# Later running-sum adds in the attention turns, and PE warm-up matmuls ahead of the two expert phases

A Trainium2 kernel in raw Bass, reviewed for correctness before it was run.

## The reference

~~~python
import numpy as np
import jax
import jax.numpy as jnp
def _softmax(x, axis=-1):
    return jax.nn.softmax(x, axis=axis)
def _gelu(x):
    return jax.nn.gelu(x, approximate=True)
def _silu(x):
    return jax.nn.silu(x)
def _sigmoid(x):
    return jax.nn.sigmoid(x)
def _layernorm(x, axis=-1, eps=1e-05):
    m = jnp.mean(x, axis=axis, keepdims=True)
    v = jnp.var(x, axis=axis, keepdims=True)
    return (x - m) / jnp.sqrt(v + eps)
def _scatter_add(tgt, idx, src, axis=0):
    return tgt.at[idx].add(src)
def _segment_sum(src, seg, n):
    return jax.ops.segment_sum(src, seg, n)
kernel_name = 'mk_seq_postln_d2_jaxref_r8_462d90'
def setup_inputs(seed: int=0):
    np.random.seed(seed)
    _w = jnp.asarray
    def _L0_attn_setup():
        import math
        import jax, jax.numpy as jnp
        import numpy as np
        HEADS = 16
        DIM_HEAD = 64
        NUM_NULL_KV = 2
        ATTN_SCALE = 8.0
        LN_EPS = 1e-05
        def _alibi_slopes(heads):
            start = 2.0 ** (-2.0 ** (-(math.log2(heads) - 3.0)))
            return np.array([start * start ** i for i in range(heads)], dtype=np.float32)
        def _l2norm(t):
            return t / jnp.maximum(jnp.linalg.norm(t, axis=-1, keepdims=True), 1e-12)
        key = jax.random.key(seed)
        ks = jax.random.split(key, 5)
        b, n, dim = (4, 256, 128)
        return {'x': jax.random.normal(ks[0], (b, n, dim), dtype=jnp.float32), 'gamma': jnp.ones((dim,), dtype=jnp.float32), 'w_q': jax.random.normal(ks[1], (dim, HEADS * DIM_HEAD), dtype=jnp.float32) * 0.02, 'w_kv': jax.random.normal(ks[2], (dim, 2 * HEADS * DIM_HEAD), dtype=jnp.float32) * 0.02, 'null_kv': jax.random.normal(ks[3], (HEADS, 2 * NUM_NULL_KV, DIM_HEAD), dtype=jnp.float32), 'q_scale': jnp.ones((DIM_HEAD,), dtype=jnp.float32), 'k_scale': jnp.ones((DIM_HEAD,), dtype=jnp.float32), 'w_out': jax.random.normal(ks[4], (HEADS * DIM_HEAD, dim), dtype=jnp.float32) * 0.02}
    _L0_attn_in = _L0_attn_setup()
    def _L0_ffn_setup():
        import jax, jax.numpy as jnp
        import numpy as np
        S, B, H, I, E = (64, 2, 128, 352, 8)
        key = jax.random.key(seed)
        ks = jax.random.split(key, 5)
        return {'hidden_states': jax.random.normal(ks[0], (S, B, H), dtype=jnp.float32), 'router_w': jax.random.normal(ks[1], (E, H), dtype=jnp.float32) * 0.02, 'gate_w': jax.random.normal(ks[2], (E, I, H), dtype=jnp.float32) * 0.02, 'up_w': jax.random.normal(ks[3], (E, I, H), dtype=jnp.float32) * 0.02, 'down_w': jax.random.normal(ks[4], (E, H, I), dtype=jnp.float32) * 0.02}
    _L0_ffn_in = _L0_ffn_setup()
    def _L1_attn_setup():
        import jax, jax.numpy as jnp
        import numpy as np
        import math
        EMBED_DIM = 128
        NUM_HEADS = 16
        HEAD_DIM = EMBED_DIM // NUM_HEADS
        T, N = (128, 8)
        key = jax.random.key(seed)
        k1, k2, k3, k4 = jax.random.split(key, 4)
        scale = 0.02
        x = jax.random.normal(k1, (T, N, EMBED_DIM), dtype=jnp.float32)
        q_weight = jax.random.normal(k2, (EMBED_DIM, NUM_HEADS, HEAD_DIM), dtype=jnp.float32) * scale
        v_weight = jax.random.normal(k3, (EMBED_DIM, NUM_HEADS, HEAD_DIM), dtype=jnp.float32) * scale
        out_w = jax.random.normal(k4, (EMBED_DIM, EMBED_DIM), dtype=jnp.float32) * scale
        out_b = jnp.zeros((EMBED_DIM,), dtype=jnp.float32)
        return {'x': x, 'q_weight': q_weight, 'v_weight': v_weight, 'out_w': out_w, 'out_b': out_b}
    _L1_attn_in = _L1_attn_setup()
    def _L1_ffn_setup():
        import jax, jax.numpy as jnp
        import numpy as np
        B, S, D = (2, 256, 128)
        I = 64
        E = 16
        TOP_K = 2
        def _mlp(x, wg, wu, wd):
            return jnp.einsum('bsi,id->bsd', jax.nn.silu(x @ wg) * (x @ wu), wd)
        key = jax.random.key(seed)
        ks = jax.random.split(key, 10)
        sc_d = 1.0 / np.sqrt(D)
        sc_i = 1.0 / np.sqrt(I)
        return {'x': jax.random.normal(ks[0], (B, S, D), dtype=jnp.float32), 'gate_w': jax.random.normal(ks[1], (D, E), dtype=jnp.float32) * sc_d, 'gate_b': jnp.zeros((E,), dtype=jnp.float32), 'shared_wg': jax.random.normal(ks[2], (D, I), dtype=jnp.float32) * sc_d, 'shared_wu': jax.random.normal(ks[3], (D, I), dtype=jnp.float32) * sc_d, 'shared_wd': jax.random.normal(ks[4], (I, D), dtype=jnp.float32) * sc_i, 'experts_wg': jax.random.normal(ks[5], (E, D, I), dtype=jnp.float32) * sc_d, 'experts_wu': jax.random.normal(ks[6], (E, D, I), dtype=jnp.float32) * sc_d, 'experts_wd': jax.random.normal(ks[7], (E, I, D), dtype=jnp.float32) * sc_i}
    _L1_ffn_in = _L1_ffn_setup()
    _d = {'L0_attn_x': _L0_attn_in['x'], 'L0_attn_gamma': _L0_attn_in['gamma'], 'L0_attn_w_q': _L0_attn_in['w_q'], 'L0_attn_w_kv': _L0_attn_in['w_kv'], 'L0_attn_null_kv': _L0_attn_in['null_kv'], 'L0_attn_q_scale': _L0_attn_in['q_scale'], 'L0_attn_k_scale': _L0_attn_in['k_scale'], 'L0_attn_w_out': _L0_attn_in['w_out'], 'L0_ffn_router_w': _L0_ffn_in['router_w'], 'L0_ffn_gate_w': _L0_ffn_in['gate_w'], 'L0_ffn_up_w': _L0_ffn_in['up_w'], 'L0_ffn_down_w': _L0_ffn_in['down_w'], 'L1_attn_q_weight': _L1_attn_in['q_weight'], 'L1_attn_v_weight': _L1_attn_in['v_weight'], 'L1_attn_out_w': _L1_attn_in['out_w'], 'L1_attn_out_b': _L1_attn_in['out_b'], 'L1_ffn_gate_w': _L1_ffn_in['gate_w'], 'L1_ffn_gate_b': _L1_ffn_in['gate_b'], 'L1_ffn_shared_wg': _L1_ffn_in['shared_wg'], 'L1_ffn_shared_wu': _L1_ffn_in['shared_wu'], 'L1_ffn_shared_wd': _L1_ffn_in['shared_wd'], 'L1_ffn_experts_wg': _L1_ffn_in['experts_wg'], 'L1_ffn_experts_wu': _L1_ffn_in['experts_wu'], 'L1_ffn_experts_wd': _L1_ffn_in['experts_wd']}
    _x0 = _d['L0_attn_x']
    _d['L0_attn_x'] = jax.random.normal(jax.random.fold_in(jax.random.key(seed), 1), (4, 1024, 128), dtype=_x0.dtype)
    del _x0
    return _d
def reference(L0_attn_x, L0_attn_gamma, L0_attn_w_q, L0_attn_w_kv, L0_attn_null_kv, L0_attn_q_scale, L0_attn_k_scale, L0_attn_w_out, L0_ffn_router_w, L0_ffn_gate_w, L0_ffn_up_w, L0_ffn_down_w, L1_attn_q_weight, L1_attn_v_weight, L1_attn_out_w, L1_attn_out_b, L1_ffn_gate_w, L1_ffn_gate_b, L1_ffn_shared_wg, L1_ffn_shared_wu, L1_ffn_shared_wd, L1_ffn_experts_wg, L1_ffn_experts_wu, L1_ffn_experts_wd):
    def _L0_attn_ref(x, gamma, w_q, w_kv, null_kv, q_scale, k_scale, w_out):
        import math
        import jax, jax.numpy as jnp
        import numpy as np
        HEADS = 16
        DIM_HEAD = 64
        NUM_NULL_KV = 2
        ATTN_SCALE = 8.0
        LN_EPS = 1e-05
        def _alibi_slopes(heads):
            start = 2.0 ** (-2.0 ** (-(math.log2(heads) - 3.0)))
            return np.array([start * start ** i for i in range(heads)], dtype=np.float32)
        def _l2norm(t):
            return t / jnp.maximum(jnp.linalg.norm(t, axis=-1, keepdims=True), 1e-12)
        b, n, dim = x.shape
        mu = jnp.mean(x, axis=-1, keepdims=True)
        var = jnp.mean(jnp.square(x - mu), axis=-1, keepdims=True)
        xn = (x - mu) * jax.lax.rsqrt(var + LN_EPS) * gamma
        q = (xn @ w_q).reshape(b, n, HEADS, DIM_HEAD).transpose(0, 2, 1, 3)
        kv = xn @ w_kv
        k, v = jnp.split(kv, 2, axis=-1)
        k = k.reshape(b, n, HEADS, DIM_HEAD).transpose(0, 2, 1, 3)
        v = v.reshape(b, n, HEADS, DIM_HEAD).transpose(0, 2, 1, 3)
        nkv = null_kv.reshape(HEADS, NUM_NULL_KV, 2, DIM_HEAD)
        nk = jnp.broadcast_to(nkv[:, :, 0][None], (b, HEADS, NUM_NULL_KV, DIM_HEAD))
        nv = jnp.broadcast_to(nkv[:, :, 1][None], (b, HEADS, NUM_NULL_KV, DIM_HEAD))
        k = jnp.concatenate([nk, k], axis=2)
        v = jnp.concatenate([nv, v], axis=2)
        q = _l2norm(q) * q_scale
        k = _l2norm(k) * k_scale
        sim = jnp.einsum('bhid,bhjd->bhij', q, k) * ATTN_SCALE
        j = n + NUM_NULL_KV
        rows = jnp.arange(n)
        cols = jnp.arange(j)
        dist = -jnp.abs(cols[None, :] - (rows[:, None] + NUM_NULL_KV)).astype(sim.dtype)
        slopes = jnp.asarray(_alibi_slopes(HEADS))
        sim = sim + dist[None, None] * slopes[None, :, None, None]
        causal_mask = cols[None, :] > rows[:, None] + NUM_NULL_KV
        neg = -jnp.finfo(sim.dtype).max
        sim = jnp.where(causal_mask[None, None], neg, sim)
        attn = jax.nn.softmax(sim, axis=-1)
        out = jnp.einsum('bhij,bhjd->bhid', attn, v)
        out = out.transpose(0, 2, 1, 3).reshape(b, n, HEADS * DIM_HEAD)
        return out @ w_out
    def _L0_ffn_ref(hidden_states, router_w, gate_w, up_w, down_w):
        import jax, jax.numpy as jnp
        import numpy as np
        S, B, H, I, E = (64, 2, 128, 352, 8)
        router_logits = jnp.einsum('sbh,eh->sbe', hidden_states, router_w)
        routing_indices = jnp.argmax(router_logits, axis=-1)
        out = jnp.zeros_like(hidden_states)
        for e in range(E):
            mask = (routing_indices == e)[..., None]
            xe = jnp.where(mask, hidden_states, 0.0)
            g = jnp.einsum('sbh,ih->sbi', xe, gate_w[e])
            u = jnp.einsum('sbh,ih->sbi', xe, up_w[e])
            ye = jnp.einsum('sbi,hi->sbh', jax.nn.silu(g) * u, down_w[e])
            out = out + jnp.where(mask, ye, 0.0)
        return out
    def _L1_attn_ref(x, q_weight, v_weight, out_w, out_b):
        import jax, jax.numpy as jnp
        import numpy as np
        import math
        EMBED_DIM = 128
        NUM_HEADS = 16
        HEAD_DIM = EMBED_DIM // NUM_HEADS
        T, N = (128, 8)
        head_dim = q_weight.shape[-1]
        inv_sqrt_d = 1.0 / math.sqrt(head_dim)
        q = jnp.einsum('tbm,mhd->tbhd', x, q_weight)
        k = q
        q_sq = jnp.einsum('tbhd,tbhd->tbh', q, q)
        k_sq = jnp.einsum('sbhd,sbhd->sbh', k, k)
        qk = jnp.einsum('tbhd,sbhd->tsbh', q, k)
        squared_dist = q_sq[:, None] + k_sq[None, :] - 2.0 * qk
        attn_logits = -squared_dist * inv_sqrt_d
        attn_weights = jax.nn.softmax(attn_logits, axis=1)
        A = jnp.einsum('mhd,nhd->hmn', q_weight, q_weight) * inv_sqrt_d
        XA = jnp.einsum('tbm,hmn->tbhn', x, A)
        PXA = jnp.einsum('tsbh,sbhm->tbhm', attn_weights, XA)
        Tn, Bn = (x.shape[0], x.shape[1])
        PXAV = jnp.einsum('tbhm,mhd->tbhd', PXA, v_weight).reshape(Tn, Bn, -1)
        return PXAV @ out_w.T + out_b
    def _L1_ffn_ref(x, gate_w, gate_b, shared_wg, shared_wu, shared_wd, experts_wg, experts_wu, experts_wd):
        import jax, jax.numpy as jnp
        import numpy as np
        B, S, D = (2, 256, 128)
        I = 64
        E = 16
        TOP_K = 2
        def _mlp(x, wg, wu, wd):
            return jnp.einsum('bsi,id->bsd', jax.nn.silu(x @ wg) * (x @ wu), wd)
        router_logits = jax.nn.sigmoid(x @ gate_w + gate_b)
        expert_values, expert_indices = jax.lax.top_k(router_logits, k=TOP_K)
        expert_values = expert_values / jnp.sum(expert_values, axis=-1, keepdims=True)
        hg = jnp.einsum('bsd,edi->bsei', x, experts_wg)
        hu = jnp.einsum('bsd,edi->bsei', x, experts_wu)
        all_outputs = jnp.einsum('bsei,eid->bsed', jax.nn.silu(hg) * hu, experts_wd)
        selected = jnp.take_along_axis(all_outputs, expert_indices[..., None], axis=2)
        expert_weighted = jnp.sum(expert_values[..., None] * selected, axis=2)
        return x + _mlp(x, shared_wg, shared_wu, shared_wd) + expert_weighted
    x = L0_attn_x
    x = _layernorm(x + _L0_attn_ref(x, L0_attn_gamma, L0_attn_w_q, L0_attn_w_kv, L0_attn_null_kv, L0_attn_q_scale, L0_attn_k_scale, L0_attn_w_out), axis=-1)
    x = _layernorm(x + _L0_ffn_ref(x, L0_ffn_router_w, L0_ffn_gate_w, L0_ffn_up_w, L0_ffn_down_w), axis=-1)
    x = _layernorm(x + _L1_attn_ref(x, L1_attn_q_weight, L1_attn_v_weight, L1_attn_out_w, L1_attn_out_b), axis=-1)
    x = _layernorm(x + _L1_ffn_ref(x, L1_ffn_gate_w, L1_ffn_gate_b, L1_ffn_shared_wg, L1_ffn_shared_wu, L1_ffn_shared_wd, L1_ffn_experts_wg, L1_ffn_experts_wu, L1_ffn_experts_wd), axis=-1)
    return x
_drawn_inputs = setup_inputs
def setup_inputs(seed=0):
    import zlib
    import numpy as np
    out = dict(_drawn_inputs(seed))
    spreads = {'L0_attn_gamma': (1.0, 0.2),
     'L0_attn_q_scale': (1.0, 0.6),
     'L0_attn_k_scale': (1.0, 0.6),
     'L1_attn_out_b': (0.0, 0.1),
     'L1_ffn_gate_b': (0.0, 0.1)}
    factors = {'L1_attn_q_weight': 8.0, 'L1_attn_v_weight': 8.0, 'L1_attn_out_w': 8.0}
    for name, (base, spread) in spreads.items():
        noise = np.random.default_rng([zlib.crc32(name.encode()), seed]).standard_normal(out[name].shape)
        drawn = base * np.exp(spread * noise) if base else spread * noise
        out[name] = jnp.asarray(drawn.astype(out[name].dtype))
    for name, factor in factors.items():
        out[name] = (out[name] * factor).astype(out[name].dtype)
    return out
~~~

## The kernel before

This version passed the check below.

Parts that the change does not touch are left out, as marked.

~~~python
from contextlib import ExitStack
import numpy as np
import concourse.bass as bass
from concourse import mybir
F32 = mybir.dt.float32
BF16 = mybir.dt.bfloat16
I32 = mybir.dt.int32
U32 = mybir.dt.uint32
ALU = mybir.AluOpType
ACT = mybir.ActivationFunctionType
AX = mybir.AxisListType
P = 128
NB, SEQ, D = 4, 1024, 128
TT = SEQ // P
H, DH = 16, 64
NNULL = 2
HG = 4
NG = H // HG
TURNS = NB * NG
KW = HG * DH
NKEY = SEQ + NNULL
NKT = (NKEY + P - 1) // P
Q0 = [max(0, P * j - NNULL) for j in range(NKT)]
NQ = [SEQ - q for q in Q0]
GROUP = 17
RANKS = DH - 3
ATT_SCALE = 8.0
CEN = SEQ // 2
LIFT = 40.0
EPS = 1e-5
CREDIT = 1
# ... lines 32 to 34 left out
CH = NB * P
# ... lines 36 to 39 left out
ZR = 19
GAP = TURNS * ZR * P - E0 * NB * SEQ
PAIRS = [(t, s) for t in range(NB) for s in range(t + 1, NB)]
# ... lines 43 to 50 left out
FLAT = tuple(g for g in range(NG) if width(HG * g) >= 2 * P)
BLOCKS = [[SEQ // width(HG * g + h) if g in FLAT else 1 for h in range(HG)] for g in range(NG)]
KEYS = NKT * max(sum(n) for n in BLOCKS)
TAB = KEYS + TT * HG
def constants():
# ... lines 56 to 90 left out
    rank = np.concatenate([np.tile(E0 - np.arange(E0), NB), np.tile(E1 - np.arange(E1), NB)])
# ... lines 92 to 100 left out
def build(nc, a, out):
    ctx = ExitStack()
    with ctx:
        def sb(name, shape, dt=F32, scope=ctx):
            return scope.enter_context(nc.sbuf_tensor(name, shape, dt))
        def ps(name, shape, dt=F32, scope=ctx):
            return scope.enter_context(nc.psum_tensor(name, shape, dt))
        X = sb("X", [P, TT, NB, D])
        idf = sb("idf", [P, P])
        idb = sb("idb", [P, P], BF16)
        rank = sb("rank", [P, NB * (E0 + E1)])
# ... lines 112 to 117 left out
        st_zy = ctx.enter_context(nc.semaphore("st_zy"))
        st_z, zero_ok = ctx.enter_context(nc.semaphore("st_z")), ctx.enter_context(nc.semaphore("zero_ok"))
        def chunk(t, c):
            return t[:, bass.ds(c, 1), :, :].rearrange("p a b d -> p (a b) d")
        class Norm:
            def __init__(self, name, slots=1, since=0):
                s = lambda n: ctx.enter_context(nc.semaphore(f"{name}_{n}"))
# ... lines 125 to 176 left out
        NBLK = 40
        FULL = NB * SEQ
        xg = nc.dram_tensor("xg", (E0 * FULL + GAP, D), F32).ap()
        yg = nc.dram_tensor("yg", (E0 * FULL + GAP, D), F32).ap()
# ... lines 181 to 185 left out
        ld_r, put = ctx.enter_context(nc.semaphore("ld_r")), ctx.enter_context(nc.semaphore("put"))
# ... lines 187 to 199 left out
        with ExitStack() as sc:
            def s1(name):
                spent.append(nc.alloc_semaphore(name))
# ... lines 203 to 206 left out
            GK = sb("GK", [P, NKEY], BF16, sc)
            E = sb("E", [P, TT, 2, 2, DH], BF16, sc)
# ... lines 209 to 221 left out
            xnt = nc.dram_tensor("xnt", (P, NB, TT, P), F32).ap()
# ... lines 223 to 232 left out
            R = sb("R", [P, TT, 2 * HG, 3], BF16, sc)
            RT = sb("RT", [6 * HG, SEQ], BF16, sc)
            GQ = sb("GQ", [P, 2, 2, SEQ], BF16, sc)
            QT = sb("QT", [P, 2, 2, SEQ], F32, sc)
            KT = sb("KT", [P, 2, 2, NKEY], F32, sc)
            V = sb("V", [P, 2, NKT, KW], F32, sc)
# ... lines 239 to 241 left out
            OT = sb("OT", [P, 2, SEQ], F32, sc)
            rden = sb("rden", [P, 2, 4, 4], F32, sc)
            part = sb("part", [P, 2, 2, 4, D], F32, sc)
            xtr = sb("xtr", [P, CH], F32, sc)
            flat = xtr[:, 0:4 * 4 * 3 * HG].rearrange("p (a n) -> p a n", a=4)
            warmed = xtr[:, CH - 1:CH]
            rtop = sb("rtop", [P, 2, NB], F32, sc)
            req, rkey = sb("req", [P, NB, E0], F32, sc), sb("rkey", [P, NB, E0], F32, sc)
            rhot = sb("rhot", [P, NB, E0], BF16, sc)
            rspot = sb("rspot", [P, 2, NB, E0], F32, sc)
            S = [ps(f"S{i}", [P, SEQ], F32, sc) for i in range(2)]
            O = ps("O", [P, SEQ], F32, sc)
            W = [ps(f"W{i}", [P, 512], F32, sc) for i in range(2)]
# ... lines 255 to 270 left out
            HALF_AT = {NG * (b + 1) + 1 + g: (TT // NB * b + g, b, NB * g) for b in range(NB - 1) for g in range(TT // NB)}
            STEPS = 2 * NKT
            PAST_OUT, PAST_ADD, PAST_SUM = 12, 16, 2
            def probs(p, jt):
                return Psum[:, p] if jt == 0 else Pr[(jt - 1) % 4][:]
            AT = {"P00": "0b", "P01": "0b", "P02": "1b", "P03": "2a", "N0": "3b", "T0": "4b", "V3": "4b", "P10": "5a", "P11": "5b",
# ... lines 277 to 279 left out
            BANK = dict(zip(AT, (0, 1, 1, 0, 0, 0, 1, 1, 0, 1, 0, 1, 0, 0, 1, 0, 1, 1, 0, 0, 1, 0, 1, 0, 1, 0, 0, 1, 0, 0, 1)))
            PROJ = (("P00", "P01", "P02", "P03"), ("P10", "P11", "P12", "P13"))
            NORMS, TURNED, EDGE, ROOTS = ("N0", "N1"), ("T0", "T1"), ("E0", "E1"), ("R0", "R1")
            VALS = ("V0", "V1", "V2", "V3")
            SPREAD = (("S00", "S01", "S02", "S03"), ("S10", "S11", "S12", "S13"))
            PAIR_BEFORE = {"P03": (1, 1), "N0": (1, 2), "T0": (1, 3), "V3": (1, 3), "R0": (0, 1), "S00": (0, 2), "S01": (0, 2),
                           "S02": (0, 3), "S03": (0, 3)}
            PREP_BEFORE = (("T1", "E0", ("R0", None), ("S00", "S01")), ("P00", "P02", ("P03", None), ("N0", None)))
# ... lines 288 to 302 left out
            AHEAD = 4
            AT_LAPS = {6: (2, 3), 8: (4, 5), 9: (6, 7)}
            DVE_LAPS = {4: (2, 3), 6: (4, 5), 8: (6, 7)}
            ACT_LAPS = {7: (2, 3), 8: (4, 5), 10: (6, 7)}
            def half_of(h):
                return X[:, 4 * (h % 2):4 * (h % 2) + 4, h // 2, :]
            xns0 = [xn[:], Psum[:, 1, 0, 0:CH].rearrange("p (b d) -> p b d", b=NB)]
            def bcast(ap, shape):
                return ap.broadcast_to(shape)
            block = sc.enter_context(nc.Block())
            @block.sync
            def _(sp):
# ... lines 315 to 325 left out
                load_batch(0)
                sp.dma_start(idf[:], a["c_idf"]).then_inc(ld_f, 16)
                sp.dma_start(gam[:], a["gamma"]).then_inc(ld_f, 16)
                load_weights(0, 0)
# ... lines 330 to 367 left out
            LDC, LDW = 16 * 11, 16 * 6
            @block.tensor
            def _(pe):
# ... lines 371 to 404 left out
                def norms_turned(n, c, alone):
# ... lines 406 to 408 left out
                    for u in range(4):
                        last = nc.tensor.transpose(W[BANK[k]][:, u * P:(u + 1) * P], rows_n[:, u * P:(u + 1) * P], idf[:])
                    last.then_inc(prep_mm, 1)
                def vals(n, r, j, alone):
# ... lines 413 to 444 left out
                def route_rows(n):
# ... lines 446 to 448 left out
                    for u in range(NB):
                        last = nc.tensor.transpose(W[BANK["XR"]][:, u * P:(u + 1) * P], X[:, first_tile + u, b, :], idf[:])
                    last.then_inc(prep_mm, 1)
                def route_logits(n):
# ... lines 453 to 553 left out
                def masses_turned(t, p, ahead):
# ... lines 555 to 562 left out
                    for u in range(4):
                        last = nc.tensor.transpose(W[1][:, u * P:(u + 1) * P], rows_d[:, u * P:(u + 1) * P], idf[:])
                    last.then_inc(out_mm, 1)
                def outputs(t, r, lap, p, half_, ahead):
# ... lines 567 to 615 left out
                def turned(h):
# ... lines 617 to 619 left out
                    for b in range(NB):
                        last = nc.tensor.transpose(S[h % 2][:, b * P:(b + 1) * P], xns0[h % 2][:, b, :], idf[:])
                    last.then_inc(xnt_mm, 1)
                pe.wait_ge(ld_f, 32)
                turned(0)
                turned(1)
                for s in range(STEPS + 1):
                    prepare(0, 0, 0, f"{s}a", True)
                    prepare(0, 0, 0, f"{s}b", True)
                    if s == 2:
                        pe.wait_ge(ld_c, LDC)
                        pe.wait_ge(ld_w, LDW)
                        pe.wait_ge(null_k, 1)
                        nc.tensor.transpose(O[:, 0:H * NNULL], nk2[:].rearrange("p a d -> p (a d)"), idf[0:H * NNULL, 0:H * NNULL]).then_inc(null_t, 1)
                        nc.tensor.matmul(S[0][:, 0:D], w1q[:, 0, :], w1v[:], start=True, stop=True).then_inc(g_mm, 1)
                        pe.wait_ge(lim_ok, 3)
# ... lines 636 to 652 left out
            def _(act):
# ... lines 654 to 741 left out
                def settled(h):
# ... lines 743 to 746 left out
                    else:
                        to = xnst[:, h % 2]
                        if h >= AHEAD + 2:
                            act.wait_ge(st_xn[h % 2], 16 * ((h - AHEAD) // 2))
                    nc.scalar.activation(to, S[h % 2][:, 0:CH].rearrange("p (b n) -> p b n", b=NB), ACT.Copy,
                                         scale=gam[:, 0:1]).then_inc(xnt_ok, 1)
                act.wait_ge(consts, 1)
# ... lines 754 to 778 left out
            def _(dve):
# ... lines 780 to 949 left out
                    dve.wait_ge(rh_ok, m + 2)
                    dve.sem_inc(prep_ev[BANK["XK"]], 1)
                    dve.wait_ge(rq_ok, m + 1)
                    with nc.allow_low_precision("row numbers"):
                        nc.vector.tensor_reduce(place[:, first_tile:first_tile + NB, b], rspot[:, 1], AX.X, ALU.add).then_inc(rd_ok, 1)
                def masses_out(t, p):
                    dve.wait_ge(out_mm, formed(t, p, 0))
                    hold(dve)
                    nc.vector.tensor_copy(rows_d[:], W[0][:]).then_inc(out_ev[0], 1)
                def shares_out(t, p):
                    dve.wait_ge(out_mm, formed(t, p, 1))
                    hold(dve)
                    nc.vector.reciprocal(rden[:, p], W[1][:].rearrange("p (u j x) -> p u j x", u=4, j=4)[:, :, :, 0]).then_inc(out_ev[1], 1)
                def outputs_out(t, p, half_):
                    for hh in range(2):
                        dve.wait_ge(out_mm, formed(t, p, 2 + 2 * half_ + hh))
                        if hh == 0:
                            dve.wait_ge(out_ev[1], stored(t, p, 1, 1))
                            dve.wait_ge(x_sum, PAST_SUM + 4 * t + 2 * p + half_ - 1)
                        hold(dve)
                        nc.vector.tensor_tensor(part[:, half_, hh], W[hh][:].rearrange("p (u d) -> p u d", u=4),
                                                rden[:, p, :, 2 * half_ + hh].unsqueeze(2).broadcast_to([P, 4, D]),
                                                ALU.mult).then_inc(out_ev[hh], 1)
                def gather(t, p, half_):
                    b = t // NG
                    dve.wait_ge(out_ev[0], stored(t, p, 0, half_ + 2))
                    dve.wait_ge(out_ev[1], stored(t, p, 1, half_ + 2))
                    hold(dve)
                    nc.vector.tensor_tensor(part[:, half_, 0], part[:, half_, 0], part[:, half_, 1], ALU.add).then_inc(summed, 1)
                    dve.wait_ge(summed, 4 * t + 2 * p + half_ + 1)
                    hold(dve)
                    x = X[:, 4 * half_:4 * half_ + 4, bass.ds(b, 1), :].rearrange("p u a d -> p (u a) d")
                    nc.vector.tensor_tensor(x, x, part[:, half_, 0], ALU.add).then_inc(x_sum, 1)
                def turn(t, r, ahead):
                    past = not isinstance(t, int) or t
                    for s in range(STEPS):
                        if s == 0 and past:
                            prepare(t, r, "18a")
                            add(t - 1, 1, NKT - 1)
                            gather(t - 1, 0, 0)
                            gather(t - 1, 0, 1)
                        if s in (5, 6) and past:
                            gather(t - 1, 1, s - 5)
                        if s == 1 and past:
                            masses_out(t - 1, 1)
                        if s in (3, 4) and past:
                            outputs_out(t - 1, 1, s - 3)
                        if s == 10:
                            masses_out(t, 0)
                        if s in (12, 13):
                            outputs_out(t, 0, s - 12)
                        if ahead:
                            prepare(t + 1, 1 - r, f"{s}a")
                        late = {12: (), 13: (11, 12), 16: (15,)}
                        if s and (s - 1) % NKT and s not in late:
                            add(t, (s - 1) // NKT, (s - 1) % NKT)
                        if s == 2 and past:
                            shares_out(t - 1, 1)
                        if s == 11:
                            shares_out(t, 0)
                        if ahead:
                            prepare(t + 1, 1 - r, f"{s}b")
                        for k in late.get(s, ()):
                            add(t, k // NKT, k % NKT)
                        if t in HALF_AT and s == 2:
                            route_stats(t)
                        if t in HALF_AT and s == 5:
                            route_apply(t)
                def finish(t):
                    add(t, 1, NKT - 1)
                    gather(t, 0, 0)
                    gather(t, 0, 1)
                    masses_out(t, 1)
                    shares_out(t, 1)
                    for half_ in range(2):
                        outputs_out(t, 1, half_)
                        gather(t, 1, half_)
                nc.vector.memset(zero[:], 0.0).then_inc(zero_ok, 1)
                nc.vector.memset(half[:, 0, :], -0.5)
                nc.vector.memset(half[:, 1, :], 0.5).then_inc(consts, 1)
                nc.vector.memset(ones[:], 1.0)
                nc.vector.memset(xT[:, :, 0:NNULL], 0.0).then_inc(consts, 1)
                dve.wait_ge(ld_x[0], 16)
                for h in range(2):
                    first.vector_stats(dve, half_of(h), h)
                for h in range(2):
                    first.vector_apply(dve, half_of(h), xns0[h], h)
                dve.wait_ge(ld_c, LDC)
                dve.wait_ge(ld_w, LDW)
                nc.vector.scalar_tensor_tensor(scl[:, 2:3], scl[:, 0:1], ATT_SCALE, scl[:, 1:2], ALU.mult, ALU.mult).then_inc(scale_ok, 1)
                dve.wait_ge(scale_ok, 1)
                nc.vector.tensor_scalar(sums[:, 0, 2:4], sums[:, 0, 0:2], scl[:, 2:3], scl[:, 2:3], ALU.mult, ALU.mult).then_inc(consts, 1)
                nc.vector.tensor_scalar(lim[:, 0:1], scl[:, 2:3], -1.0, None, ALU.mult).then_inc(lim_ok, 1)
                dve.wait_ge(lim_ok, 1)
                nc.vector.tensor_tensor(lim[:, 1:2], lim[:, 0:1], scl[:, 2:3], ALU.max).then_inc(lim_ok, 1)
                nc.vector.memset(rows_n[:, 0:P], 1.0)
                dve.wait_ge(lim_ok, 2)
                dve.wait_ge(ld_f, 32)
                nc.vector.tensor_scalar(rows_n[:, P:2 * P], idf[:], lim[:, 1:2], None, ALU.mult).then_inc(lim_ok, 1)
                nc.vector.tensor_tensor(nks[:, 1, :], nks[:, 0, :], nks[:, 0, :], ALU.mult).then_inc(null_ss, 1)
                dve.wait_ge(null_ss, 1)
                nc.vector.tensor_reduce(nkss[:, 0:1], nks[:, 1, :], AX.X, ALU.add).then_inc(null_ss, 1)
                dve.wait_ge(null_ss, 2)
                nc.vector.tensor_scalar(nkss[:, 0:1], nkss[:, 0:1], 1e-24, None, ALU.max).then_inc(null_ss, 1)
                dve.wait_ge(null_rn, 1)
                nc.vector.tensor_scalar(nk2[:], nks[:, 0, :].unsqueeze(1).broadcast_to([H * NNULL, 2, DH]), nkss[:, 1:2], None,
                                        ALU.mult).then_inc(null_k, 1)
# ... lines 1057 to 1157 left out
        nc.all_engine_barrier()
        gu0 = sb("gu0", [P, E0, 2 * I0])
        dw0 = sb("dw0", [P, E0, NK0, D])
        gw1 = sb("gw1", [P, NE1 * I1])
        uw1 = sb("uw1", [P, NE1 * I1])
        dw1 = sb("dw1", [P, NJ1, D])
# ... lines 1164 to 1167 left out
        s2 = lambda name: ctx.enter_context(nc.semaphore(name))
        ld_g, ld_3 = s2("ld_g"), s2("ld_3")
        st_y = [s2(f"st_y{i}") for i in range(4)]
        TOK = "p (b n) -> p b n"
        with ExitStack() as sc:
            def s3(name):
                return ctx.enter_context(nc.semaphore(name))
            norms = [norm, norm1]
            nr = lambda c: c // 2
            RG = TT // NB
            steps = routes[:, E0:E0 + TT * NB]
            jays = routes[:, E0 + TT * NB:E0 + TT * NB + NBLK]
            below = routes[:, E0 + TT * NB + NBLK:].rearrange("p (e f) -> p e f", e=E0)
            xts = sb("xts0", [P, 2, CH], F32, sc)
            eq0 = sb("eq0", [P, NB, E0], F32, sc)
            key0 = sb("key0", [P, NB, E0], F32, sc)
# ... lines 1184 to 1201 left out
            B = [ps(f"B{i}", [P, 512], F32, sc) for i in range(8)]
            T, R0, RK, TOT = B[0:2], B[2:4], B[4:6], B[6:8]
            G, U, XP, HP, YP = B[0:2], B[2:4], B[4], B[5:7], B[7]
# ... lines 1205 to 1227 left out
            def _(sp):
                sp.dma_start(gu0[:], a["gu0"]).then_inc(ld_g, 16)
                sp.dma_start(dw0[:], a["dw0"]).then_inc(ld_g, 16)
                sp.dma_start(rw1[:], a["rw1"]).then_inc(ld_3, 16)
                sp.dma_start(gb1[:], a["gb1"].partition_broadcast(P)).then_inc(ld_3, 16)
                sp.dma_start(ob1[:], a["ob1"].partition_broadcast(P)).then_inc(ld_3, 16)
                for dst, src in ((gw1, "gw1"), (uw1, "uw1"), (dw1, "dw1"), (sel1, "c_sel1")):
                    sp.dma_start(dst[:], a[src].bitcast(dst.dtype)).then_inc(ld_3, 16)
                sp.wait_ge(cnt, 9)
# ... lines 1237 to 1243 left out
                    sp.dma_start(xb[:, ph, :], rows(xg, j)).then_inc(ld_xb[ph], 16)
                def store(j, ph):
                    sp.wait_ge(y_ev, j + 1)
                    sp.dma_start(rows(yg, j), yb[:, ph, :]).then_inc(st_y[ph], 16)
                for j in range(8):
                    load(j, j % 4)
                    if j >= 6:
                        store(j - 6, (j - 6) % 4)
                for i in range((NBLK - 8) // 4):
                    for r in range(4):
                        load(4 * i + (r + 8), r)
                        store(4 * i + (r + 2), (r + 2) % 4)
                for j in range(NBLK - 6, NBLK):
                    store(j, j % 4)
            @block.tensor
            def _(pe):
                def turned(c):
                    pe.wait_ge(norms[c % 2].done, nr(c) + 1)
                    if c >= 2:
                        pe.wait_ge(t_ok, c - 1)
                    for b in range(NB):
                        last = nc.tensor.transpose(T[c % 2][:, b * P:(b + 1) * P], X[:, NB * c + b, NB - 1, :], idf[:])
                    last.then_inc(t_mm, 1)
                def logits(c):
                    pe.wait_ge(t_ok, c + 1)
                    if c >= 2:
                        pe.wait_ge(pick, 5 * c - 8)
                    for b in range(NB):
                        last = nc.tensor.matmul(R0[c % 2][:, b * E0:(b + 1) * E0], xts[:, c % 2, b * P:(b + 1) * P], rw0[:],
                                                start=True, stop=True)
                    last.then_inc(r0_mm, 1)
                def ranks(c):
                    pe.wait_ge(pick, 5 * c + 5)
                    if c >= 2:
                        pe.wait_ge(rk_ok, c - 1)
                        pe.wait_ge(hold_ok, c - 1)
                    hot = hot0[:, c % 2].rearrange("p b e -> p (b e)")
                    nc.tensor.matmul(RK[c % 2][:, 0:NB * E0], tri[:, 0, :], hot, start=True, stop=False)
                    for b in range(1, NB):
                        nc.tensor.matmul(RK[c % 2][:, b * E0:NB * E0], tri[:, 1, :], hot[:, 0:(NB - b) * E0],
                                         start=False, stop=b == NB - 1)
                    for b in range(NB):
                        last = nc.tensor.matmul(TOT[c % 2][:, 0:E0], tri[:, 1, :], hot[:, b * E0:(b + 1) * E0],
                                                start=b == 0, stop=b == NB - 1)
                    last.then_inc(rk_mm, 1)
                for c in range(RG + 2):
                    if c < RG:
                        turned(c)
                    if 1 <= c <= RG:
                        logits(c - 1)
                    if c >= 2:
                        ranks(c - 2)
                pe.wait_ge(ld_g, 32)
                pe.wait_ge(cnt, 9)
                pe.wait_ge(hold_ok, RG)
                pe.wait_ge(rk_ok, RG)
                def turn(j, ph, lap):
                    pe.wait_ge(ld_xb[ph], 16 * (lap + 1))
                    since(pe, x_ev, j)
                    nc.tensor.transpose(XP[:, 0:P], xb[:, ph, :], idf[:]).then_inc(x_mm, 1)
                def expert(j):
                    return pe.value_load(e_of[0:1, bass.ds(j, 1)], min_val=0, max_val=E0 - 1)
                def gate_up(j, ph):
                    e = expert(j)
                    pe.wait_ge(x_ev, j + 1)
                    since(pe, hid_ok, j - 1)
                    w = gu0[:, bass.ds(e, 1), :].rearrange("p a n -> p (a n)")
                    nc.tensor.matmul(G[ph % 2][:, 0:I0], xbt[:, ph % 2, :], w[:, 0:I0], start=True, stop=True).then_inc(g_mm2, 1)
                    nc.tensor.matmul(U[ph % 2][:, 0:I0], xbt[:, ph % 2, :], w[:, I0:], start=True, stop=True).then_inc(u_mm, 1)
                def turn_hid(j, ph):
                    pe.wait_ge(hid_ok, j + 1)
                    since(pe, h_ev, j - 1)
                    for k, (at, n) in enumerate(KB0):
                        last = nc.tensor.transpose(HP[ph % 2][0:n, k * P:(k + 1) * P], hid[:, ph % 2, at:at + n], idf[:])
                    last.then_inc(h_mm, 1)
                def down(j, ph):
                    e = expert(j)
                    pe.wait_ge(h_ev, j + 1)
                    since(pe, y_ev, j)
                    for k, (at, n) in enumerate(KB0):
                        last = nc.tensor.matmul(YP[:, 0:D], hts[0:n, ph % 2, k, :],
                                                dw0[0:n, bass.ds(e, 1), k, :].rearrange("p a d -> p (a d)"),
                                                start=k == 0, stop=k == NK0 - 1)
                    last.then_inc(dn, 1)
                def step(s, ph, lap):
                    if real(s + 1):
                        gate_up(s + 1, (ph + 1) % 4)
                    if real(s + 2):
                        turn(s + 2, (ph + 2) % 4, lap(2))
                    if real(s):
                        turn_hid(s, ph)
                    if real(s - 1):
                        down(s - 1, (ph + 3) % 4)
                steady(pe, step)
            @block.scalar
            def _(act):
                for c in range(RG):
                    act.wait_ge(t_mm, c + 1)
                    if c >= 2:
                        act.wait_ge(r0_mm, c - 1)
                    nc.scalar.copy(xts[:, c % 2, :], T[c % 2][:]).then_inc(t_ok, 1)
                def step(s, ph, lap):
                    if real(s + 1):
                        j, k = s + 1, (ph + 1) % 2
                        act.wait_ge(g_mm2, j + 1)
                        since(act, hid_ok, j - 1)
                        nc.scalar.activation(sg[:, k, :], G[k][:, 0:I0], ACT.Silu).then_inc(sil, 1)
# ... lines 1351 to 1355 left out
                    if real(s):
                        act.wait_ge(h_mm, s + 1)
                        since(act, dn, s - 1)
                        nc.scalar.copy(hts[:, ph % 2].rearrange("p k n -> p (k n)"), HP[ph % 2][:, 0:NK0 * P]).then_inc(h_ev, 1)
                steady(act, step)
            @block.vector
            def _(dve):
# ... lines 1363 to 1414 left out
                for k in range(2):
                    nc.vector.memset(HP[k][KB0[-1][1]:P, (NK0 - 1) * P:NK0 * P], 0.0)
                def step(s, ph, lap):
                    if real(s + 1):
# ... lines 1419 to 1439 left out
        with ExitStack() as sc:
            def s4(name):
                return ctx.enter_context(nc.semaphore(name))
            n2, n4 = (lambda c: 1 + c), (lambda c: 1 + c)
            NP = len(PAIRS)
            yin = sb("yin", [P, 2, NB, D], F32, sc)
            XT = sb("XT", [P, 2, CH], F32, sc)
            comb1 = sb("comb1", [3 * NE1, 2, CH], BF16, sc)
            xts = sb("xts", [P, CH], F32, sc)
            sg = sb("sg", [P, 2, CH], F32, sc)
            hid = sb("hid", [P, 3, CH], F32, sc)
            ys = sb("ys", [P, CH], F32, sc)
            dif = sb("dif", [P, NP, D], F32, sc)
            sqd = sb("sqd", [P, NP, D], F32, sc)
# ... lines 1454 to 1459 left out
            o1 = sb("o1", [P, NB, D], F32, sc)
            ots1 = sb("ots1", [P, CH], F32, sc)
            x2 = sb("x2", [P, NB, D], F32, sc)
            y1 = sb("y1", [P, NB, D], F32, sc)
# ... lines 1464 to 1471 left out
            w3 = sb("w3", [P, NB, 3, NE1], BF16, sc)
            raw = sb("raw", [P, 2, CH], F32, sc)
            xs = sb("xs", [P, NB, D], F32, sc)
            G = [ps(f"G3{i}", [P, CH], F32, sc) for i in range(2)]
            U = [ps(f"U3{i}", [P, CH], F32, sc) for i in range(2)]
            M = ps("M3", [P, CH], F32, sc)
            Y = ps("Y3", [P, CH], F32, sc)
            W = ps("W3", [P, 2, CH], F32, sc)
            T = W[:, 0, :].rearrange("p (b n) -> p b n", b=NB)
            Y1 = W[:, 1, :].rearrange("p (b n) -> p b n", b=NB)
            QV = W[:].rearrange("p k n -> p (k n)").rearrange("p (b n) -> p b n", b=NB)
            R = W[:, 1, 0:NB * E1].rearrange("p (b e) -> p b e", b=NB)
            C = W[0:3 * NE1, 0, 0:CH // 2].bitcast(BF16)
            T5 = Y1
            ROWS = [min(P, NE1 * I1 - P * j) for j in range(NJ1)]
# ... lines 1487 to 1499 left out
            LAG, LEAD = 2, 3
            KS = NJ1 * TT
# ... lines 1502 to 1520 left out
            def _(pe):
                def rows_turned(c):
# ... lines 1523 to 1525 left out
                    for b in range(NB):
                        last = nc.tensor.transpose(T[:, b, :], x2[:, b, :], idf[:])
                    last.then_inc(x2_mm, 1)
                def project(c):
# ... lines 1530 to 1535 left out
                def sums_turned(c):
# ... lines 1537 to 1540 left out
                    for b in range(NB):
                        last = nc.tensor.transpose(T[:, b, :], o1[:, b, :], idf[:])
                    last.then_inc(o_mm, 1)
                def form(c):
# ... lines 1545 to 1551 left out
                def normed_turned(c):
# ... lines 1553 to 1556 left out
                    for b in range(NB):
                        last = nc.tensor.transpose(T[:, b, :], X[:, c, b, :], idf[:])
                    last.then_inc(x3_mm, 1)
                def route(c):
# ... lines 1561 to 1570 left out
                    pe.wait_ge(ots_ok, c + 1)
                    pe.wait_ge(x2_ok, min(c + 2, TT))
                    for b in range(NB):
                        last = nc.tensor.transpose(C[:, b * P:(b + 1) * P],
                                                   w3[:, b, :, :].rearrange("p a e -> p (a e)"), idb[:])
                    last.then_inc(c_mm, 1)
                def gate_up(c, j):
                    n, k = ROWS[j], NJ1 * c + j
                    if j == 0:
                        pe.wait_ge(x3_ok, c + 1)
                    wait_some(pe, prod_ok, k - 1)
                    for w, o in ((gw1, G), (uw1, U)):
                        last = nc.tensor.matmul(o[k % 2][0:n, :], w[:, j * P:j * P + n], XT[:, c % 2, :], start=True, stop=True)
                    last.then_inc(gu5, 1)
                def share(c, j):
                    k = NJ1 * c + j
                    if j == 0:
                        pe.wait_ge(c_ok, c + 1)
                    wait_some(pe, hid5_ok, k)
                    nc.tensor.matmul(M[:], sel1[:, j, :], comb1[:, c % 2, :], start=True, stop=True).then_inc(m5, 1)
                def down(k):
                    c, j = k // NJ1, k % NJ1
                    if j == 0:
                        wait_some(pe, ys5_ok, c)
                    pe.wait_ge(hid5_ok, k + 1)
                    nc.tensor.matmul(Y[:], dw1[0:ROWS[j], j, :], hid[0:ROWS[j], k % 3, :], start=j == 0,
                                     stop=j == NJ1 - 1).then_inc(dn5, 1)
                def last_turned(c):
                    pe.wait_ge(ys5_ok, c + 1)
                    pe.wait_ge(qv_ok, min(c + 3, TT))
                    pe.wait_ge(yb_ok, min(c + 2, TT))
                    pe.wait_ge(lg_ok, min(c + 2, TT))
                    wait_some(pe, x5_ok, c)
                    for b in range(NB):
                        last = nc.tensor.transpose(T5[:, b, :], ys[:, b * P:(b + 1) * P], idf[:])
                    last.then_inc(y5_t, 1)
                def slot(u, j):
                    n, i = net_slot(u, j)
                    k = NJ1 * n + i
                    if live(n):
                        gate_up(n, i)
                    if j == 0 and live(u - 1):
                        form(u - 1)
                    if i == 0 and live(n):
                        combine(n)
                    if 0 <= k - LAG < KS:
                        down(k - LAG)
                    if j == 0 and live(u):
                        rows_turned(u)
                    if live(n):
                        share(n, i)
                    if j == 1 and live(u):
                        project(u)
                    if j == 8 and live(u - 2):
                        last_turned(u - 2)
                    if j == 2 and live(u - 1):
                        normed_turned(u - 1)
                    if j == 3 and live(u - 1):
                        route(u - 1)
                    if j == 8 and live(u):
                        sums_turned(u)
                pe.wait_ge(ld_3, 16 * 7)
                periods(slot)
            @block.scalar
            def _(act):
                def rows_normed(c):
                    wait_some(act, yb_pre, c)
                    wait_some(act, x2_mm, c)
                    norm.scalar_apply(act, X[:, c], x2, n2(c))
                def rows_home(c):
                    act.wait_ge(x2_mm, c + 1)
                    wait_some(act, qv_mm, c)
                    nc.scalar.copy(xts[:].rearrange(TOK, b=NB), T).then_inc(x2_ok, 1)
                def queries_values(c):
                    act.wait_ge(qv_mm, c + 1)
                    wait_some(act, pr_ok, 2 * c)
                    wait_some(act, dif_ok, c)
                    nc.scalar.copy(qv[:].rearrange("p a b d -> p b a d"),
                                   QV.rearrange("p b (a d) -> p b a d", a=2)).then_inc(qv_ok, 1)
                def squares(c):
                    act.wait_ge(dif_ok, c + 1)
                    wait_some(act, dist_ok, c)
                    nc.scalar.activation(sqd[:], dif[:], ACT.Square).then_inc(sqd_ok, 1)
                def exponentials(c):
                    act.wait_ge(dist_ok, c + 1)
                    act.wait_ge(init, 3)
                    wait_some(act, wn_ok, c)
                    at = 0
                    for t in range(NB - 1):
                        n = NB - 1 - t
                        w = dist[:, at:at + n, :]
                        nc.scalar.activation(wf[:, t, t + 1:NB, :], w, ACT.Exp, scale=-(DH1 ** -0.5))
                        last = nc.scalar.activation(wf[:, t + 1:NB, t, :], w, ACT.Exp, scale=-(DH1 ** -0.5))
                        at += n
                    last.then_inc(wf_ok, 1)
                def sums_home(c):
                    act.wait_ge(o_mm, c + 1)
                    wait_some(act, y_mm, c)
                    nc.scalar.copy(ots1[:].rearrange(TOK, b=NB), T).then_inc(ots_ok, 1)
                def normed_home(c):
                    act.wait_ge(x3_mm, c + 1)
                    if c >= 2:
                        act.wait_ge(gu5, NJ1 * (c - 1))
                        act.wait_ge(r_mm, c - 1)
                    nc.scalar.copy(XT[:, c % 2, :].rearrange(TOK, b=NB), T).then_inc(x3_ok, 1)
                def sigmoids(c):
                    act.wait_ge(lg_ok, c + 1)
                    wait_some(act, ex1_ok, c)
                    nc.scalar.activation(sc1[:, 1], sc1[:, 0], ACT.Exp, scale=-1.0).then_inc(ex_ok, 1)
                def shares_home(c):
                    act.wait_ge(c_mm, c + 1)
                    if c >= 2:
                        act.wait_ge(m5, NJ1 * (c - 1))
                    nc.scalar.copy(comb1[:, c % 2, :], C).then_inc(c_ok, 1)
                def silu(c, j):
                    n, k = ROWS[j], NJ1 * c + j
# ... lines 1687 to 1904 left out
def layout(x):
# ... lines 1906 to 1923 left out
    return {
        "x": f(x["L0_attn_x"].reshape(NB, TT, P, D).transpose(2, 1, 0, 3)),
        "gamma": f(x["L0_attn_gamma"].reshape(P, 1)),
        "q_scale": f(np.tile(x["L0_attn_q_scale"], 2).reshape(P, 1)), "k_scale": f(np.tile(x["L0_attn_k_scale"], 2).reshape(P, 1)),
# ... lines 1928 to 1931 left out
        "rw0": f(x["L0_ffn_router_w"].T),
        "gu0": f(np.concatenate([x["L0_ffn_gate_w"], x["L0_ffn_up_w"]], axis=1).transpose(2, 0, 1)),
        "dw0": dw0.reshape(P, E0, NK0, D),
        "w1_q": f(q1), "w1_q_t": f(q1.T), "w1_v": f(x["L1_attn_v_weight"].reshape(D, H1 * DH1)),
        "w1_o": f(x["L1_attn_out_w"].T), "ob1": f(x["L1_attn_out_b"]),
        "rw1": f(x["L1_ffn_gate_w"]), "gb1": f(x["L1_ffn_gate_b"]),
        "gw1": f(gate), "uw1": f(up), "dw1": dw1,
    }
def kernel(**inputs):
# ... lines 1941 to 1947 left out
    for name, arr in data.items():
        arrays[f"in_{name}"] = arr
        aps[name] = nc.dram_tensor(f"in_{name}", arr.shape, _mybir.dt.from_np(arr.dtype), kind="ExternalInput").ap()
    out = nc.dram_tensor("out", (P, TT, NB, D), F32, kind="ExternalOutput").ap()
# ... lines 1952 to 1955 left out
~~~

## The change

The change tunes the schedule without altering the mathematics. In the attention turns, VectorE defers some probability additions so that the preparation of the next turn is served sooner. In both expert phases, TensorE runs dummy matmuls on weights that are already loaded, into banks not yet carrying results. This keeps its clock gate open while it waits for routing or for the first rows.

~~~diff
--- before.py
+++ after.py
@@ -999,9 +999,9 @@
                         if s in (12, 13):
                             outputs_out(t, 0, s - 12)
                         if ahead:
                             prepare(t + 1, 1 - r, f"{s}a")
-                        late = {12: (), 13: (11, 12), 16: (15,)}
+                        late = {12: (), 13: (11,), 14: (), 15: (12, 13), 16: (14, 15)}
                         if s and (s - 1) % NKT and s not in late:
                             add(t, (s - 1) // NKT, (s - 1) % NKT)
                         if s == 2 and past:
                             shares_out(t - 1, 1)
@@ -1293,8 +1293,10 @@
                         logits(c - 1)
                     if c >= 2:
                         ranks(c - 2)
                 pe.wait_ge(ld_g, 32)
+                for _ in range(9):
+                    nc.tensor.matmul(HP[0][:], idf[:], gu0[:, 0, 0:512], start=True, stop=True)
                 pe.wait_ge(cnt, 9)
                 pe.wait_ge(hold_ok, RG)
                 pe.wait_ge(rk_ok, RG)
                 def turn(j, ph, lap):
@@ -1620,17 +1622,23 @@
                     if live(n):
                         share(n, i)
                     if j == 1 and live(u):
                         project(u)
+                    if (u, j) == (0, 1):
+                        keep_warm(9)
                     if j == 8 and live(u - 2):
                         last_turned(u - 2)
                     if j == 2 and live(u - 1):
                         normed_turned(u - 1)
                     if j == 3 and live(u - 1):
                         route(u - 1)
                     if j == 8 and live(u):
                         sums_turned(u)
+                def keep_warm(n):
+                    for _ in range(n):
+                        nc.tensor.matmul(M[:], idf[:], gw1[:, 0:CH], start=True, stop=True)
                 pe.wait_ge(ld_3, 16 * 7)
+                keep_warm(11)
                 periods(slot)
             @block.scalar
             def _(act):
                 def rows_normed(c):
~~~

## The check

The check is the build for the chip, then a run in the instruction-level simulator with its race detector on. The run must end, and the outputs must be finite and agree with the reference within bounds. The ways it can end:

A. it passes
B. a data race: two accesses to the same memory (SBUF, PSUM or DRAM) that nothing orders, a PSUM bank conflict among them
C. a semaphore race: a wait that different increments can meet, or an increment or clear that is not ordered with a wait and can change what the wait sees
D. deadlock or hang: instructions wait on each other for ever, whether the build finds the cycle, the simulator stops, or the run times out
E. NaN or inf turns up in an output or on the way
F. wrong values: finite, but they differ from the reference by more than the check allows
G. a read of memory that was never written or still holds another tile's data, or an access out of bounds
H. the build refuses the kernel: no space, an operand or instruction that the hardware rules do not allow, or a check of the builder such as low-precision accumulation
I. the chip stops the program with an error

## The review, before the run

**Deferred adds.** `NKT` is 9. The old table gave adds 11 and 12 at step 13, 13 and 14 at their own steps, and 15 at step 16. The new one gives 11 at step 13, 12 and 13 at step 15, 14 and 15 at step 16, and 16 at step 17. Add 17 stays in `add(t - 1, 1, NKT - 1)` or `finish`. Every index occurs once and in the old order, so counts on the adds' semaphore still mean the same thing. Two adds back to back already occurred at step 13.

The cost is slack on `Pr[(jt - 1) % 4]`. The exponential of step 16 (jt 7, slot 2) reuses the slot of add 12, which now comes after `prepare(..., "15b")` instead of after "13b". Step 17 reuses the slot of add 13, also at the end of step 15. A cycle would need PE or ACT to require exponential 16 before finishing its own "15b". The PE and ACT turn bodies are not shown. With two score tensors and the same step labels this looks safe, but a small deadlock chance remains.

**Warm-up before the layer-0 expert loop.** This is the place that deserves the least trust. The banks are `RK, TOT = B[4:6], B[6:8]` and `XP, HP = B[4], B[5:7]`. So `HP[0]` is `B[5]`, which is also `RK[1]`.

`RG = TT // NB = 2`, so `ranks(0)` and `ranks(1)` both run. `ranks(1)` writes `RK[1][:, 0:NB * E0]`, which is `B[5]` columns 0 to 31, and signals `rk_mm`. VectorE then has to read those ranks and signal `rk_ok`.

PE goes straight on to `pe.wait_ge(ld_g, 32)` and the nine matmuls into `HP[0][:]`, all 128 partitions by 512 columns. `ld_g` is raised only by the `gu0` and `dw0` loads, issued first on the SP queue. It says nothing about VectorE's progress.

The waits that release the bank, `pe.wait_ge(hold_ok, RG)` and `pe.wait_ge(rk_ok, RG)`, now stand after the warm-up. The waits inside `ranks(1)` are `rk_ok >= c - 1` and similar, and they apply only for c >= 2. Nothing orders VectorE's read of `RK[1]` before the overwrite. If the load arrives early, the ranks are replaced by gate weights. If it arrives late, the accesses are still unordered.

The same bank has a second conflict. VectorE executes `nc.vector.memset(HP[k][KB0[-1][1]:P, (NK0 - 1) * P:NK0 * P], 0.0)`. With I0 = 352 that is partitions 96 to 127, columns 256 to 383 of `B[5]` for k = 0. The warm-up writes those words too, with no semaphore either way. Previously PE first wrote `HP` in `turn_hid`, behind `hid_ok`, which VectorE raises after the memset. The Trainium skill's PSUM page says PE and VectorE in one bank and quadrant must be kept apart by semaphores, and that the hardware does not arbitrate.

The lost zeros alone would not change the result, because `down` reads only `hts[0:n]` with n = 96 for the last block.

**Warm-up in the last phase.** `keep_warm(11)` follows `ld_3 >= 16 * 7`, and seven loads feed `ld_3`, so `gw1` is present. `M` is first used by `share`, which runs only for a live n. At u = 0 no n is live yet, so `keep_warm(9)` at (0, 1) precedes every reader of `M`. Later writes come from PE in program order. If `periods` passes a symbolic u, `(u, j) == (0, 1)` relies on how that object compares, which is a small build risk.

**Checked and safe.**
- Shapes: `gu0[:, 0, 0:512]` lies inside 704 columns, and `gw1[:, 0:CH]` inside `NE1 * I1`.
- Each output is 512 fp32, exactly one bank.
- `idf` is loaded long before.
- `start=True, stop=True` leaves no accumulation open, and later transposes and matmuls start afresh.
- `keep_warm` is defined before `periods(slot)` calls it.

Chances: A 7%, B 80%, C 1%, D 5%, E 1%, F 3%, G 1%, H 2%, I 0%.

Forecast: B.

## The result

The version failed with a data race.

~~~text
PsumBankConflict: PSUM bank conflict (core 0): PE WRITE(B5) and the earlier DVE READ(B5) both use PSUM bank 5, partitions 0-31, and nothing orders them: the earlier instruction is DVE instruction #1415 and engine PE is only synchronized with DVE instructions through #1410. Two engines may not access one 2048-byte PSUM bank within the same 32-partition quadrant at the same time, reads included and whether or not their bytes overlap (here partitions 0-127 on DVE and 0-127 on PE): the bank is one single-ported RAM per partition and the hardware does not arbitrate. On trn2 the NEFF runs to completion and NRT reports TRAINIUM_NC_ERROR_TYPE_PSUM_COLLISION (NRT_EXEC_COMPLETED_WITH_ERR, code 1004), a colliding read can return corrupted data and a colliding Activation or DVE write is mostly dropped; measured for every pairing of a PE write, an Activation read or write and a DVE read or write in one block, clean across quadrants and across banks. Order the two with a semaphore wait, or put them on different banks. (neuron-cc's scheduler fences such pairs, in a pass concourse does not run; Tile serializes the accesses to each PSUM bank.)
Prior Instruction I-20470 : DVE TensorTensor wait:S[hold_ok]>=1 out=[dt.float32@spot_set:[[64, 128], [1, 32]]] in=[dt.float32@B5_set:[[512, 128], [1, 32]], dt.float32@held_set:[[8, 128], [0, 4], [1, 8]]] op=AluOpType.add  update:S[rk_ok]++1
Current Instruction I-17439 :  PE Matmult wait:S[ld_g]>=32 out=[dt.float32@B5_set:[[512, 128], [1, 512]]] in=[dt.float32@gu0_set:[[5632, 128], [1, 512]], dt.float32@idf_set:[[128, 128], [1, 128]]] start_tensor_calc=True stop_tensor_calc=True tile_size=(128, 128) tile_position=(0, 0) 
~~~

## The repair

A later version passed the same check. Against the failing version:

~~~diff
--- before.py
+++ after.py
@@ -1288,23 +1288,23 @@
                     last.then_inc(rk_mm, 1)
                 for c in range(RG + 2):
                     if c < RG:
                         turned(c)
                     if 1 <= c <= RG:
                         logits(c - 1)
                     if c >= 2:
                         ranks(c - 2)
                 pe.wait_ge(ld_g, 32)
-                for _ in range(9):
-                    nc.tensor.matmul(HP[0][:], idf[:], gu0[:, 0, 0:512], start=True, stop=True)
                 pe.wait_ge(cnt, 9)
                 pe.wait_ge(hold_ok, RG)
                 pe.wait_ge(rk_ok, RG)
+                for _ in range(7):
+                    nc.tensor.matmul(U[0][:], idf[:], gu0[:, 0, 0:512], start=True, stop=True)
                 def turn(j, ph, lap):
                     pe.wait_ge(ld_xb[ph], 16 * (lap + 1))
                     since(pe, x_ev, j)
                     nc.tensor.transpose(XP[:, 0:P], xb[:, ph, :], idf[:]).then_inc(x_mm, 1)
                 def expert(j):
                     return pe.value_load(e_of[0:1, bass.ds(j, 1)], min_val=0, max_val=E0 - 1)
                 def gate_up(j, ph):
                     e = expert(j)
                     pe.wait_ge(x_ev, j + 1)
@@ -1607,22 +1607,22 @@
                         last = nc.tensor.transpose(T5[:, b, :], ys[:, b * P:(b + 1) * P], idf[:])
                     last.then_inc(y5_t, 1)
                 def slot(u, j):
                     n, i = net_slot(u, j)
                     k = NJ1 * n + i
                     if live(n):
                         gate_up(n, i)
                     if j == 0 and live(u - 1):
                         form(u - 1)
+                    if 0 <= k - LAG < KS:
+                        down(k - LAG)
                     if i == 0 and live(n):
                         combine(n)
-                    if 0 <= k - LAG < KS:
-                        down(k - LAG)
                     if j == 0 and live(u):
                         rows_turned(u)
                     if live(n):
                         share(n, i)
                     if j == 1 and live(u):
                         project(u)
                     if (u, j) == (0, 1):
                         keep_warm(9)
                     if j == 8 and live(u - 2):
~~~

## Which parts matter

Each of these was run through the same check:

- only the part of the repair at lines 1297 to 1298 (from `for _ in range(9):`) of the failing version: passed the check
- only the part of the repair at lines 1302 to 1302 (from `def turn(j, ph, lap):`) of the failing version: failed with a data race, as before
- only the part of the repair at lines 1616 to 1619 (from `if i == 0 and live(n):`) of the failing version: failed with a data race, as before

## Why

**The fault.** In the layer-0 expert phase one bank has two names. `T, R0, RK, TOT = B[0:2], B[2:4], B[4:6], B[6:8]` makes `RK[1]` bank `B[5]`. `G, U, XP, HP, YP = B[0:2], B[2:4], B[4], B[5:7], B[7]` makes `HP[0]` the same bank. The change placed the second of these lines, in a loop of nine, directly after the first, a load wait that already stood after the routing loop:

`pe.wait_ge(ld_g, 32)`
`nc.tensor.matmul(HP[0][:], idf[:], gu0[:, 0, 0:512], start=True, stop=True)`

`RG = TT // NB` is 8 // 4 = 2, so the loop over `RG + 2` runs `ranks(0)` and `ranks(1)`. `ranks(1)` writes `RK[1][:, 0:NB * E0]`, which is 32 columns of `B[5]`, and raises `rk_mm`. VectorE must then add the held counts to those ranks. The tool's prior instruction is that add: it reads `B5_set:[[512, 128], [1, 32]]` and `held_set`, waits `S[hold_ok]>=1`, writes `spot_set`, and updates `S[rk_ok]++1`. With `RG` = 2, the only odd chunk is 1, so the rank read from `B[5]` belongs to chunk 1.

PE does not wait for that `rk_ok` before the warm-up. In `ranks(1)` the waits on `rk_ok` and `hold_ok` sit under `if c >= 2`. The wait `pick >= 10` guards the inputs of `ranks(1)` and cannot cover a read of its output. `ld_g` is raised only by the `gu0` and `dw0` loads. So PE's knowledge of VectorE ends at #1410, while the read is #1415, as the message says. The wait that would cover it, `rk_ok` at `RG`, stands below the warm-up.

**The repair.** It deletes the two-line loop and puts seven matmuls into `U[0]` after `pe.wait_ge(rk_ok, RG)`. Deleting the loop alone passed the check, so the deletion is what removes the fault. That run kept the deferred adds and both `keep_warm` calls, so neither breaks the check.

The insertion at line 1302 alone, with the old loop still in place, failed as before. It only restores the warm-up in a safe place. The add itself raises `rk_ok`, so `rk_ok >= 2` proves both rank reads complete. `U[0]` is `B[2]`, the old `R0[0]`, whose logits `ranks(0)` already put behind a `pick` wait. This bank also stays clear of VectorE's memset of `HP[k]`, which no PE wait shown at that point covers. The whole repair is a cure and not a silencing, because the order it uses is a real completion signal.

The swap of `down` and `combine` in `slot` has nothing to do with this fault: alone it failed as before, and without it the deletion passed.

**Not settled.** Moving the old loop below the `rk_ok` wait but leaving it on `HP[0]` was not run. By the code, the memset of the same bank would remain unordered with it. The tool stopped at the first conflict, so whether it would also have reported the memset is not shown.

## On a chip

It could do harm. The skill's PSUM page records that a PE write and a VectorE read in one bank and quadrant at the same time raise `PSUM_COLLISION` with status 1004 and mostly return wrong data. Even without an overlap in time, an early load would let the weights overwrite ranks not yet read; whether the loads land early enough on a chip is not shown by any run.

## The review in hindsight

The forecast was right, and the tool named the same pair of accesses. The deciding step was resolving both names to a bank, "`HP[0]` is `B[5]`, which is also `RK[1]`", and then asking what PE had waited on: "`ld_g` is raised only by the `gu0` and `dw0` loads", with `rk_ok` waited on only below the new matmuls.

There is one gap in the argument. The review says of `ranks(1)` that its waits "apply only for c >= 2". That skips `pe.wait_ge(pick, 5 * c + 5)`, which applies to every chunk and does tie PE to VectorE. The conclusion stands, because the rank add consumes the output of `ranks(1)` and must come after the matmuls that follow that wait, but the review should have closed that path.

The second conflict it named, with the memset on `HP[0]`, is sound by the lines shown but was neither confirmed nor refuted by the run. The concerns about the deferred adds and about `(u, j) == (0, 1)` did not come to anything: a version with both passed.

## What to carry to other kernels

A dummy matmul is a full PSUM write, so treat its target as a new writer of that bank. When one pool of banks carries names from two phases, resolve each name to its bank number and find each other engine's last read or write under the old name. Check that the warm-up stands after a wait or a barrier that covers the completion of each of those accesses; here the wait on the loads, `ld_g`, proved only that the operands had arrived. Check also for engine writes such as memsets that prepare the bank for its new role.
